# A change to a kernel

A Trainium2 kernel in raw Bass. Each change is traced through the code before it is run; then its result is given, and at the end why.

## The inputs

From the reference program:

~~~python
kernel_name = 'mk_early_fusion_d1_tok_img768_r4_7822e2'
~~~

The reference program's inputs, by name, type and shape:

~~~text
x: float32 [32, 3, 224, 224]
txt: float32 [32, 128, 192]
L0_tok_W_lin: float32 [192, 768]
L0_tok_b_lin: float32 [192]
L0_tok_cls_token: float32 [1, 192]
L0_attn_qkv_w: float32 [3, 192, 192]
L0_attn_c_proj_w: float32 [192, 192]
L0_ffn_shared_gate: float32 [192, 384]
L0_ffn_shared_up: float32 [192, 384]
L0_ffn_shared_down: float32 [384, 192]
L0_ffn_routed_gate: float32 [3, 192, 384]
L0_ffn_routed_up: float32 [3, 192, 384]
L0_ffn_routed_down: float32 [3, 384, 192]
L0_ffn_router_w: float32 [192, 3]
L0_ffn_routing_bias: float32 [3]
~~~

## The kernel

This version passes the check below. Parts that the changes do not touch are left out, as marked.

~~~python
from contextlib import ExitStack
import concourse.bass as bass
from concourse import mybir
F32 = mybir.dt.float32
F32R = mybir.dt.float32r
I32 = mybir.dt.int32
ALU = mybir.AluOpType
ACT = mybir.ActivationFunctionType
AX_X = mybir.AxisListType.X
BATCH, CHANNELS, IMAGE = 32, 3, 224
GRID = 14
PATCH = IMAGE // GRID
PATCH_DIM = CHANNELS * PATCH * PATCH
PATCHES = GRID * GRID
TXT, DIM = 128, 192
HEADS, HEAD_DIM = 12, 16
EXPERTS, INNER = 3, 384
FFNS = EXPERTS + 1
TOKENS = 1 + PATCHES + TXT
LN_EPS, RMS_EPS, ATTN_SCALE = 1e-5, 1.1920928955078125e-07, 0.12
RSQRT_MAGIC = 0x5F3759DF
P = 128
KT = PATCH_DIM // P
TILES = 3
# ... lines 25 to 27 left out
COLS = COLS0 + 2 * P
TILE_AT = [0, COLS0, COLS0 + P]
TILE_COLS = [COLS0, P, P]
QK = 2 * DIM
REST = DIM - P
WIDE = DIM + REST
PAIRS = HEADS // 2
GROUP = 4
GROUPS = HEADS // GROUP
SLOT = 32
P_COLS = COLS + 3 * P
W_QKV, W_PROJ, W_FFN = 0, 3 * DIM, 4 * DIM
# ... lines 40 to 57 stand in the diff
    def at(self, batch, count):
        return self.per_batch * batch + count
def later(batch):
    return not (isinstance(batch, int) and batch == 0)
def build(nc, xp, txt, w_tok, bias, cls, w_a, w_b, w_down, w_router, b_router, rot_cos, rot_sin,
          mask0, mask1, identity, out):
    with ExitStack() as ctx:
        def sb(name, shape, dt=F32):
            return ctx.enter_context(nc.sbuf_tensor(name, shape, dt))
        def signal(name, per_batch):
            return Signal(ctx.enter_context(nc.semaphore(name)), per_batch)
        ident = sb("ident", [P, P])
        bias_rows = sb("bias_rows", [P, DIM])
        router_rows = sb("router_rows", [P, EXPERTS, DIM])
        router_bias = sb("router_bias", [P, EXPERTS])
        cos_t = sb("cos_t", [P, TILES, HEAD_DIM])
        sin_t = sb("sin_t", [P, TILES, HEAD_DIM // 2])
        causal0 = sb("causal0", [REAL0, COLS0])
        causal1 = sb("causal1", [P, P])
        w_tok_s = sb("w_tok_s", [P, KT, DIM])
# ... lines 78 to 80 left out
        w_down_s = sb("w_down_s", [P, UNITS, DIM])
        x_s = sb("x_s", [P, KT, PATCHES])
        h0 = sb("h0", [P, TILES, DIM])
        stats = sb("stats", [P, TILES, 6])
        mean_var = sb("mean_var", [P, TILES, 2])
        rstd = sb("rstd", [P, 4, TILES])
        x_n = sb("x_n", [P, TILES, WIDE])
        xt = sb("xt", [P, 4, COLS], F32R)
        squares = sb("squares", [P, TILES * 2 * HEADS, HEAD_DIM])
        rms = sb("rms", [P, 4, TILES * 2 * HEADS])
        rotated = sb("rotated", [P, TILES * 2 * HEADS, HEAD_DIM])
        crossed = sb("crossed", [P, TILES, 2 * HEADS, HEAD_DIM // 2])
        normed = [sb(f"{a}_normed", [P, TILES * HEADS, HEAD_DIM]) for a in "qk"]
        qk_split = [sb(f"{a}_split", [P, TILES * HEADS, 4, HEAD_DIM], F32R) for a in "qk"]
        v_ones = sb("v_ones", [P, TILES, HEADS, SLOT])
        residual = sb("residual", [P, TILES, DIM])
        qt = sb("qt", [P, PAIRS, COLS], F32R)
        kt = sb("kt", [P, PAIRS, COLS], F32R)
        probs = sb("probs", [P, 2 * GROUP, P_COLS])
        y_cols = sb("y_cols", [P, GROUPS, COLS])
        row_sum = sb("row_sum", [P, TILES, HEADS])
        y_rows = sb("y_rows", [P, TILES, WIDE])
        yt = sb("yt", [P, 4, COLS], F32R)
        h1 = sb("h1", [P, TILES, DIM])
        stats2 = sb("stats2", [P, TILES, 6])
        mean_var2 = sb("mean_var2", [P, TILES, 2])
# ... lines 107 to 113 stand in the diff
        gated = sb("gated", [P, COLS])
        ht = sb("ht", [P, 2, CHUNKS, COLS])
        o = sb("o", [P, TILES, DIM])
        ps = ctx.enter_context(nc.psum_tensor("ps", [P, 8, 512], F32))
        GATE, UP, DOWN = 5, 6, 7
        s_const = ctx.enter_context(nc.semaphore("constants_loaded"))
        RAW = 4
        s_raw = [ctx.enter_context(nc.semaphore(f"raw_weights_{j}_loaded")) for j in range(RAW)]
# ... lines 122 to 132 left out
        qk_turned = signal("qk_turned", 2 * PAIRS)
        score0_done = signal("score0_done", PAIRS)
        score1_done = signal("score1_done", PAIRS)
# ... lines 136 to 146 left out
        squared = signal("squared", 1)
        qk_hi = signal("qk_hi", 2)
        v_kept = signal("v_kept", 2)
        qt_kept = signal("qt_kept", PAIRS)
        exp0_done = signal("exp0_done", PAIRS)
        exp1_done = signal("exp1_done", PAIRS)
# ... lines 153 to 159 left out
        n1_ready = signal("n1_ready", 1)
        xt_lo = signal("xt_lo", 2)
        rot_ready = signal("rot_ready", 2)
        qk_lo = signal("qk_lo", 2)
        kt_kept = signal("kt_kept", PAIRS)
        masked = signal("masked", PAIRS)
        y_ready = signal("y_ready", 1)
        yt_lo = signal("yt_lo", 2)
        h1_ready = signal("h1_ready", 1)
        n2_ready = signal("n2_ready", 1)
        xt2_lo = signal("xt2_lo", 2)
        logit_ready = signal("logit_ready", 1)
        gate_used = signal("gate_used", UNITS)
# ... lines 173 to 179 stand in the diff
            return view.bitcast(F32)
        def hi_lo(a, part):
            first, step = ((0, 2), (0, 3))[a] if part == 0 else ((1, 2), (1, 1))[a]
            return shaped(qk_split[a][:], [[4 * HEAD_DIM, TILES * HEADS], [step * HEAD_DIM, 2], [1, HEAD_DIM]],
                          first * HEAD_DIM)
        piece = W_ALL // RAW
        raw = probs[:, :, :].rearrange("p a b -> p (a b)")
# ... lines 187 to 198 left out
        def _(sp):
# ... lines 200 to 203 left out
            sp.dma_start(h0[REAL0 - 1:REAL0, 0, :], cls).then_inc(s_const, 16)
            sp.dma_start(h0[:, 2, :], txt[0]).then_inc(txt_loaded.sem, 16)
# ... lines 206 to 208 left out
            sp.dma_start(causal0[:], mask0).then_inc(s_const, 16)
            sp.dma_start(causal1[:], mask1).then_inc(s_const, 16)
            sp.dma_start(router_rows[:].rearrange("p e d -> p (e d)"), w_router.partition_broadcast(P)).then_inc(s_const, 16)
# ... lines 212 to 218 left out
            def turn(i, s1, s2, s3):
                b1, b2, b3 = i + 1, i, i - 1
                if s1 and s2:
                    sp.wait_ge(res_kept.sem, res_kept.at(b2, 1))
                    sp.wait_ge(n1_applied.sem, n1_applied.at(b2, 1))
                    sp.dma_start(h0[:, 2, :], txt[b1]).then_inc(txt_loaded.sem, 16)
                if s1 and not (isinstance(i, int) and b1 + 1 >= BATCH):
                    sp.wait_ge(embedded.sem, embedded.at(b1, 2))
                    sp.dma_start(x_s[:], xp[b1 + 1]).then_inc(x_loaded.sem, 16)
                if s3:
                    sp.wait_ge(summed.sem, summed.at(b3, 2 * FFNS))
                    sp.dma_start(out[b3, 1:REAL0, :], o[0:PATCHES0, 0, :]).then_inc(stored.sem, 16)
                    sp.dma_start(out[b3, 0:1, :], o[PATCHES0:REAL0, 0, :]).then_inc(stored.sem, 16)
                    sp.dma_start(out[b3, REAL0:REAL0 + P, :], o[:, 1, :]).then_inc(stored.sem, 16)
                    sp.dma_start(out[b3, REAL0 + P:TOKENS, :], o[:, 2, :]).then_inc(stored.sem, 16)
# ... lines 234 to 243 left out
        def _(pe):
            def mm(dst, lhs, rhs, first, last):
                return nc.tensor.matmul(dst, lhs, rhs, start=first, stop=last)
# ... lines 247 to 263 left out
                mm(dst, wa_lo[:, w], act_t[:, 0, :], False, False)
                mm(dst, wb[:, w], act_t[:, 2, :], False, False)
                return mm(dst, wb[:, w], act_t[:, 3, :], False, True)
            def turn_rows(rows, bank_a, bank_b, done):
                for t in range(TILES):
                    last = turned(ps[:, bank_a, tile_cols(t)], rows[0:TILE_COLS[t], t, 0:P])
                last.then_inc(done.sem, 1)
# ... lines 271 to 277 stand in the diff
                    if later(b):
                        pe.wait_ge(xt2_hi.sem, xt2_hi.at(b - 1, 2))
                    if later(b):
                        pe.wait_ge(xt2_lo.sem, xt2_lo.at(b - 1, 2))
                for n in (2 * m, 2 * m + 1):
                    bank = n % 4
                    if n >= 4:
                        kept = kt_kept if n % 2 else qt_kept
                        pe.wait_ge(kept.sem, kept.at(b, m - 1))
                    for t in range(TILES):
                        r = TILE_COLS[t]
                        heads = slice(t * HEADS + 2 * m, t * HEADS + 2 * m + 2)
                        v = f32(qk_split[n % 2][0:r, heads]).rearrange("p h s d -> p (h s d)")
                        last = turned(ps[:, bank, tile_cols(t)], v)
                    last.then_inc(qk_turned.sem, 1)
            def embed(t, b):
# ... lines 294 to 297 left out
                for j in range(KT):
                    last = mm(ps[0:n, 4, t * DIM:(t + 1) * DIM], x_s[:, j, at:at + n], w_tok_s[:, j, :], j == 0, j == KT - 1)
                last.then_inc(embedded.sem, 1)
            def score(p, b):
                if p == 0:
                    pe.wait_ge(qt_kept.sem, qt_kept.at(b, PAIRS))
                    pe.wait_ge(kt_kept.sem, kt_kept.at(b, PAIRS))
                if p:
                    pe.wait_ge(exp0_done.sem, exp0_done.at(b, p))
                for j in range(2):
                    r = slice(64 * j, 64 * j + 64)
                    last = mm(ps[0:REAL0, j, 0:COLS], kt[r, p, 0:REAL0], qt[r, p, :], True, True)
                last.then_inc(score0_done.sem, 1)
                if p:
                    pe.wait_ge(exp1_done.sem, exp1_done.at(b, p))
                for j in range(2):
                    r = slice(64 * j, 64 * j + 64)
                    mm(ps[:, 2 + j, 0:2 * P], kt[r, p, tile_cols(1)], qt[r, p, TILE_AT[1]:COLS], True, True)
                    last = mm(ps[:, 2 + j, 2 * P:3 * P], kt[r, p, tile_cols(2)], qt[r, p, tile_cols(2)], True, True)
                last.then_inc(score1_done.sem, 1)
            def value(g, b, s1):
                if g == 0:
                    pe.wait_ge(v_kept.sem, v_kept.at(b, 2))
                    if s1:
# ... lines 322 to 326 left out
                for t in range(TILES):
                    k = REAL0 if t == 0 else P
                    at = [0, COLS, COLS + 2 * P][t]
                    for j in range(GROUP):
                        last = mm(ps[SLOT * j:SLOT * j + SLOT, 4, TILE_AT[t]:COLS], v_ones[0:k, t, GROUP * g + j, :],
                                  probs[0:k, base + j, at:at + COLS - TILE_AT[t]], t == 0, t == TILES - 1)
                last.then_inc(value_done.sem, 1)
            def y_to_rows(b, s1):
                pe.wait_ge(y_kept.sem, y_kept.at(b, GROUPS))
                pe.wait_ge(exp0_done.sem, exp0_done.at(b, PAIRS))
                pe.wait_ge(exp1_done.sem, exp1_done.at(b, PAIRS))
                if s1:
                    pe.wait_ge(xt_hi.sem, xt_hi.at(b + 1, 2))
                    pe.wait_ge(xt_lo.sem, xt_lo.at(b + 1, 2))
                for t in range(TILES):
                    for g in range(GROUPS):
                        last = turned(ps[:, t, g * P:(g + 1) * P], y_cols[:, g, row_cols(t)])
                    last.then_inc(y_turned.sem, 1)
            def project_qk(b, s2):
                pe.wait_ge(xt_hi.sem, xt_hi.at(b, 2))
                pe.wait_ge(xt_lo.sem, xt_lo.at(b, 2))
                if s2:
                    if later(b):
# ... lines 350 to 352 left out
            def project_v(b, s2):
                if s2:
                    if later(b):
                        pe.wait_ge(h1_ready.sem, h1_ready.at(b - 1, 1))
                for t in range(TILES):
                    last = split_by_rows(ps[:, 3 + t // 2, (t % 2) * DIM:(t % 2 + 1) * DIM], xt, row_cols(t),
                                         W_QKV + QK, W_QKV + 3 * DIM)
                    if t:
                        last.then_inc(v_done.sem, 1)
            def project_y(b):
                pe.wait_ge(yt_hi.sem, yt_hi.at(b, 2))
                pe.wait_ge(yt_lo.sem, yt_lo.at(b, 2))
                for t in range(TILES):
                    last = split_by_rows(ps[:, 3 + t // 2, (t % 2) * DIM:(t % 2 + 1) * DIM], yt, row_cols(t),
                                         W_PROJ, W_PROJ + DIM)
                    if t:
                        last.then_inc(proj_done.sem, 1)
            def unit(k, b):
# ... lines 371 to 374 left out
                if k or later(b):
                    pe.wait_ge(gate_used.sem, gate_used.at(b, k))
                split_by_cols(ps[:, GATE, 0:COLS], xt2, w).then_inc(gate_done.sem, 1)
                if k or later(b):
                    pe.wait_ge(h_ready.sem, h_ready.at(b, k))
                split_by_cols(ps[:, UP, 0:COLS], xt2, w + INNER).then_inc(up_done.sem, 1)
            def down(n, b):
                e = n // 2
                if n % 2 == 0:
                    pe.wait_ge(h_ready.sem, h_ready.at(b, CHUNKS * (e + 1)))
                if n or later(b):
                    pe.wait_ge(summed.sem, summed.at(b, n))
                for t in ([0, 1] if n % 2 == 0 else [2]):
                    for c in range(CHUNKS):
                        last = mm(ps[:, DOWN, (t % 2) * DIM:(t % 2 + 1) * DIM], ht[:, e % 2, c, row_cols(t)],
                                  w_down_s[:, CHUNKS * e + c, :], c == 0, c == CHUNKS - 1)
# ... lines 391 to 413 stand in the diff
                        project_y(b2)
                    if step == "project_qk" and s1:
# ... lines 416 to 422 stand in the diff
                        turn_rows(x_n2, 3, 4, n2_turned)
                    if step == "unit" and s3:
                        unit(k, b3)
                    if step == "down" and s3:
                        down(k, b3)
            pe.wait_ge(s_const, 16 * 10)
            pe.wait_ge(s_split, 4 * RAW)
# ... lines 430 to 432 left out
        def _(act):
            def copy(dst, src):
                return nc.scalar.activation(dst, src, ACT.Copy)
            def apply_norm(dst, src, coef):
                for t in range(TILES):
                    for a, z in ((0, 0), (P, REST)):
                        last = nc.scalar.activation(dst[:, t, a + z:DIM + z], src[:, t, a:DIM], ACT.Identity,
                                                    bias=coef[:, 3, t:t + 1], scale=coef[:, 0, t:t + 1])
# ... lines 441 to 490 stand in the diff
                                act.wait_ge(value_done.sem, value_done.at(b2 - 1, GROUPS))
                        if k == 4:
                            act.wait_ge(value_done.sem, value_done.at(b2, 1))
                        act.wait_ge(score0_done.sem, score0_done.at(b2, k + 1))
                        nc.scalar.activation(probs[0:REAL0, slot:slot + 2, 0:COLS], ps[0:REAL0, 0:2, 0:COLS],
                                             ACT.Exp, scale=ATTN_SCALE).then_inc(exp0_done.sem, 1)
# ... lines 497 to 529 stand in the diff
                        nc.scalar.activation(tanh_g[:], ps[:, GATE, 0:COLS], ACT.Tanh, scale=0.5).then_inc(tanh_done.sem, 1)
            turns(act, turn)
        @block.vector
# ... lines 533 to 601 stand in the diff
                d0 = probs[0:REAL0, slot:slot + 2, 0:COLS0]
                v.tensor_tensor(d0, d0, shaped(causal0[:], [[0, 2], [1, COLS0]]), ALU.mult)
                dve.wait_ge(exp1_done.sem, exp1_done.at(b, p + 1))
# ... lines 605 to 636 stand in the diff
                dve.wait_ge(tanh_done.sem, tanh_done.at(b, k + 1))
                v.scalar_tensor_tensor(out=gated[:], in0=tanh_g[:], scalar=1.0, in1=ps[:, GATE, 0:COLS],
                                       op0=ALU.add, op1=ALU.mult).then_inc(gate_used.sem, 1)
                dve.wait_ge(up_done.sem, up_done.at(b, k + 1))
# ... lines 641 to 647 stand in the diff
                    if later(b):
                        dve.wait_ge(stored.sem, stored.at(b - 1, 64))
                tiles = [0, 1] if n % 2 == 0 else [2]
                if e:
                    dve.wait_ge(summed.sem, summed.at(b, n - 1))
                for t in tiles:
                    d = ps[:, DOWN, (t % 2) * DIM:(t % 2 + 1) * DIM]
                    if e == 0:
                        last = v.tensor_tensor(o[:, t, :], d, h1[:, t, :], ALU.add)
                    else:
                        last = v.scalar_tensor_tensor(out=o[:, t, :], in0=d, scalar=route[:, 6, t, e - 1:e],
                                                      in1=o[:, t, :], op0=ALU.mult, op1=ALU.add)
                last.then_inc(summed.sem, 1)
# ... lines 661 to 698 stand in the diff
                                                   yr[:, :, first:HEADS, 0:HEAD_DIM],
# ... lines 700 to 708 stand in the diff
                            last = v.tensor_tensor(h1[:, 2 * h:2 * h + n, :],
# ... lines 710 to 728 stand in the diff
            v.memset(v_ones[:], 1.0)
            for j in range(RAW):
                w = slice(j * piece, (j + 1) * piece)
                dve.wait_ge(s_raw[j], 32)
                v.tensor_copy(wa_hi[:, w], raw_a[j]).then_inc(s_split, 1)
                v.tensor_copy(wb[:, w], raw_b[j]).then_inc(s_split, 1)
                dve.wait_ge(s_split, 4 * j + 2)
                v.tensor_tensor(wa_lo[:, w], raw_a[j], f32(wa_hi[:, w]), ALU.subtract).then_inc(s_split, 1)
                v.tensor_tensor(wb[REST:P, w], raw_b[j][REST:P], f32(wb[REST:P, w]), ALU.subtract).then_inc(s_split, 1)
            dve.wait_ge(s_down, 16)
            v.tensor_scalar(w_down_s[:], w_down_s[:], 0.5, None, ALU.mult).then_inc(s_halve, 1)
# ... lines 740 to 742 left out
def kernel(x, txt, L0_tok_W_lin, L0_tok_b_lin, L0_tok_cls_token, L0_attn_qkv_w, L0_attn_c_proj_w,
# ... lines 744 to 751 left out
    w_tok = np.asarray(L0_tok_W_lin).T.reshape(KT, P, DIM).transpose(1, 0, 2)
    qkv = np.asarray(L0_attn_qkv_w).transpose(2, 0, 1).reshape(DIM, 3 * DIM)
# ... lines 754 to 759 left out
    w_down = downs.reshape(UNITS, P, DIM).transpose(1, 0, 2)
    row = np.arange(P)
    pos = np.stack([np.where(row < PATCHES0, row + 1, 0), REAL0 + row, REAL0 + P + row], axis=1).astype(np.float32)
    freqs = (np.float32(1.0 / 1024.0) ** np.linspace(0.0, 1.0, HEAD_DIM // 4, dtype=np.float32)).astype(np.float32)
# ... lines 764 to 769 left out
    mask0 = (p0[:REAL0, None] <= p0[None, :]).astype(np.float32)
    mask1 = np.triu(np.ones((P, P), np.float32))
    sent = {
        "xp": xp, "txt": txt, "w_tok": w_tok, "bias": np.asarray(L0_tok_b_lin).reshape(1, DIM),
        "cls": np.asarray(L0_tok_cls_token), "w_a": w_a, "w_b": w_b, "w_down": w_down,
        "w_router": np.asarray(L0_ffn_router_w).T.reshape(1, EXPERTS * DIM),
        "b_router": np.asarray(L0_ffn_routing_bias).reshape(1, EXPERTS),
        "rot_cos": rot_cos, "rot_sin": rot_sin, "mask0": mask0, "mask1": mask1,
# ... lines 778 to 787 left out
    out = nc.dram_tensor("out_0", (BATCH, TOKENS, DIM), F32, kind="ExternalOutput").ap()
# ... lines 789 to 791 left out
~~~

## The check

Each version is built for the chip and then run in the instruction-level simulator with its race detector on. The run must end, and the outputs must be finite and agree with the reference within bounds. A version can fail by a data race, a semaphore race, a deadlock, NaN or inf, wrong values, a read of memory that it has not written, or a refusal by the build. The simulator fills memory that was never written with NaN and refuses most reads of bytes that still belong to an earlier tile.

## Change 1, to the kernel above

~~~diff
--- before.py
+++ after.py
@@ -40,18 +40,27 @@
 W_ALL = W_FFN + FFNS * 2 * INNER
 CHUNKS = INNER // P
 UNITS = FFNS * CHUNKS
-ORDER = [
-    ("residual", 0),
-    ("qk_transpose", 0), ("qk_transpose", 1), ("embed", 0), ("qk_transpose", 2), ("unit", 0),
-    ("qk_transpose", 3), ("embed", 1), ("qk_transpose", 4), ("unit", 1), ("qk_transpose", 5),
-    ("score", 0), ("norm1", 0), ("unit", 2), ("score", 1), ("down", 0), ("score", 2), ("unit", 3),
-    ("down", 1), ("value", 0), ("score", 3), ("unit", 4), ("score", 4), ("value", 1), ("unit", 5),
-    ("score", 5), ("down", 2), ("norm1_transpose", 0), ("unit", 6), ("down", 3), ("value", 2),
-    ("unit", 7), ("y_rows", 0), ("unit", 8), ("y_columns", 0), ("project_qk", 0), ("down", 4),
-    ("project_y", 0), ("norm2", 0), ("unit", 9), ("down", 5), ("rotate", 0), ("project_v", 0),
-    ("unit", 10), ("rotate", 1), ("unit", 11), ("norm2_transpose", 0), ("rotate", 2), ("down", 6),
-    ("down", 7), ("router", 0),
-]
+PE_ORDER = """
+qk_turn0 qk_turn1 embed0 qk_turn2 unit0 qk_turn3 embed1 qk_turn4 unit1 qk_turn5 score0 unit2 score1
+down0 score2 unit3 down1 value0 score3 unit4 score4 value1 unit5 score5 down2 norm1_turn unit6 down3
+value2 unit7 y_to_rows unit8 y_to_cols project_qk down4 project_y unit9 down5 project_v unit10 unit11
+norm2_turn down6 down7
+""".split()
+ACT_ORDER = """
+residual q_keep0 q_keep1 q_keep2 tanh0 q_keep3 q_keep4 tanh1 q_keep5 exp0 tanh2 exp1 exp2 norm1_apply tanh3
+y_keep0 exp3 tanh4 exp4 y_keep1 tanh5 exp5 norm1_hi tanh6 y_keep2 tanh7 tanh8 y_hi square tanh9
+norm2_apply v_keep tanh10 tanh11 norm2_hi qk_hi router_exp
+""".split()
+DVE_ORDER = """
+k_keep0 k_keep1 k_keep2 gate0 k_keep3 h0 k_keep4 gate1 k_keep5 norm1_stats mask0 norm1_newton0 gate2
+norm1_newton1 mask1 norm1_newton2 mask2 sum0 gate3 sum1 mask3 gate4 mask4 gate5 mask5 sum2 norm1_lo gate6
+sum3 gate7 y_rows gate8 y_lo h1 norm2_stats norm2_newton0 sum4 norm2_newton1 gate9 norm2_newton2 sum5
+rms_sum rms_newton0 rms_newton1 gate10 rms_newton2 rotate0 gate11 norm2_lo rotate1 lo_parts sum6 sum7
+router_dot router_pick
+""".split()
+def named(step):
+    name = step.rstrip("0123456789")
+    return (name, int(step[len(name):] or 0)) if name != "h" else (step, 0)
 class Signal:
     def __init__(self, sem, per_batch):
         self.sem, self.per_batch = sem, per_batch
@@ -107,7 +116,7 @@
         rstd2 = sb("rstd2", [P, 4, TILES])
         x_n2 = sb("x_n2", [P, TILES, WIDE])
         xt2 = sb("xt2", [P, 4, COLS], F32R)
-        junk = sb("junk", [P, DIM])
+        junk = sb("junk", [P, TILES, EXPERTS, DIM])
         logit = sb("logit", [P, TILES, EXPERTS])
         route = sb("route", [P, 8, TILES, EXPERTS])
         tanh_g = sb("tanh_g", [P, COLS])
@@ -173,7 +182,7 @@
         h_ready = signal("h_ready", UNITS)
         summed = signal("summed", 2 * FFNS)
         chain1 = signal("chain1", 31)
-        chain2 = signal("chain2", 32)
+        chain2 = signal("chain2", 24)
         def shaped(view, dims, offset=0):
             return bass.AP(view.tensor, view.offset + offset, [list(view.ap[0]), *dims])
         def f32(view):
@@ -271,7 +280,7 @@
                 for t in range(TILES):
                     last = turned(ps[:, bank_b, tile_cols(t)], rows[0:TILE_COLS[t], t, P:WIDE])
                 last.then_inc(done.sem, 1)
-            def qk_transpose(m, b, s1):
+            def qk_turn(m, b):
                 if m == 0:
                     pe.wait_ge(qk_hi.sem, qk_hi.at(b, 2))
                     pe.wait_ge(qk_lo.sem, qk_lo.at(b, 2))
@@ -391,23 +400,24 @@
                 last.then_inc(down_done.sem, 1)
             def turn(i, s1, s2, s3):
                 b1, b2, b3 = i + 1, i, i - 1
-                for step, k in ORDER:
-                    if step == "qk_transpose" and s2:
-                        qk_transpose(k, b2, s1)
+                for name in PE_ORDER:
+                    step, k = named(name)
+                    if step == "qk_turn" and s2:
+                        qk_turn(k, b2)
                     if step == "embed" and s1:
                         embed(k, b1)
                     if step == "score" and s2:
                         score(k, b2)
                     if step == "value" and s2:
                         value(k, b2, s1)
-                    if step == "norm1_transpose" and s1:
+                    if step == "norm1_turn" and s1:
                         pe.wait_ge(n1_applied.sem, n1_applied.at(b1, 1))
                         if s2:
                             pe.wait_ge(exp0_done.sem, exp0_done.at(b2, PAIRS))
                         turn_rows(x_n, 0, 1, n1_turned)
-                    if step == "y_rows" and s2:
+                    if step == "y_to_rows" and s2:
                         y_to_rows(b2, s1)
-                    if step == "y_columns" and s2:
+                    if step == "y_to_cols" and s2:
                         pe.wait_ge(y_ready.sem, y_ready.at(b2, 1))
                         turn_rows(y_rows, 3, 4, yt_turned)
                     if step == "project_y" and s2:
@@ -416,7 +426,7 @@
                         project_qk(b1, s2)
                     if step == "project_v" and s1:
                         project_v(b1, s2)
-                    if step == "norm2_transpose" and s2:
+                    if step == "norm2_turn" and s2:
                         pe.wait_ge(n2_applied.sem, n2_applied.at(b2, 1))
                         if s1:
                             pe.wait_ge(v_kept.sem, v_kept.at(b1, 2))
@@ -441,50 +451,51 @@
                 return last
             def turn(i, s1, s2, s3):
                 b1, b2, b3 = i + 1, i, i - 1
-                for step, k in ORDER:
+                for name in ACT_ORDER:
+                    step, k = named(name)
                     if step == "residual" and s2:
                         act.wait_ge(h0_ready.sem, h0_ready.at(b2, 2))
                         act.wait_ge(txt_loaded.sem, txt_loaded.at(b2, 16))
                         if later(b2):
                             act.wait_ge(h1_ready.sem, h1_ready.at(b2 - 1, 1))
                         copy(residual[:], h0[:]).then_inc(res_kept.sem, 1)
-                    if step == "norm1" and s1:
+                    if step == "norm1_apply" and s1:
                         act.wait_ge(n1_ready.sem, n1_ready.at(b1, 1))
                         if later(b1):
                             act.wait_ge(n1_turned.sem, n1_turned.at(b1 - 1, 2))
                         apply_norm(x_n, h0, rstd).then_inc(n1_applied.sem, 1)
-                    if step == "norm1_transpose" and s1:
+                    if step == "norm1_hi" and s1:
                         if later(b1):
                             act.wait_ge(v_done.sem, v_done.at(b1 - 1, 2))
                         for h in range(2):
                             act.wait_ge(n1_turned.sem, n1_turned.at(b1, h + 1))
                             copy(xt[:, 2 * h, :], ps[:, h, 0:COLS]).then_inc(xt_hi.sem, 1)
-                    if step == "project_qk" and s1:
+                    if step == "square" and s1:
                         act.wait_ge(qk_done.sem, qk_done.at(b1, TILES))
                         sq = squares[:].rearrange("p (t h) d -> p t (h d)", t=TILES)
                         nc.scalar.activation(sq, ps[:, 0:TILES, 0:QK], ACT.Square,
                                              scale=HEAD_DIM ** -0.5).then_inc(squared.sem, 1)
-                    if step == "project_v" and s1:
+                    if step == "v_keep" and s1:
                         if later(b1):
                             act.wait_ge(value_done.sem, value_done.at(b1 - 1, GROUPS))
                         for h, n in enumerate((2, 1)):
                             act.wait_ge(v_done.sem, v_done.at(b1, h + 1))
                             copy(v_ones[:, 2 * h:2 * h + n, :, 0:HEAD_DIM],
                                  ps[:, 3 + h, 0:n * DIM].rearrange("p (t h d) -> p t h d", t=n, h=HEADS)).then_inc(v_kept.sem, 1)
-                    if step == "rotate" and k == 2 and s1:
+                    if step == "qk_hi" and s1:
                         act.wait_ge(rot_ready.sem, rot_ready.at(b1, 2))
                         if later(b1):
                             act.wait_ge(qk_turned.sem, qk_turned.at(b1 - 1, 2 * PAIRS))
                         for a in range(2):
                             x = shaped(normed[a][:], [[HEAD_DIM, TILES * HEADS], [0, 2], [1, HEAD_DIM]])
                             copy(hi_lo(a, 0), x).then_inc(qk_hi.sem, 1)
-                    if step == "qk_transpose" and s2:
+                    if step == "q_keep" and s2:
                         if k == 0:
                             if later(b2):
                                 act.wait_ge(score1_done.sem, score1_done.at(b2 - 1, PAIRS))
                         act.wait_ge(qk_turned.sem, qk_turned.at(b2, 2 * k + 1))
                         copy(qt[:, k, :], ps[:, (2 * k) % 4, 0:COLS]).then_inc(qt_kept.sem, 1)
-                    if step == "score" and s2:
+                    if step == "exp" and s2:
                         slot = (2 * k) % (2 * GROUP)
                         if k == 0:
                             if later(b2):
@@ -497,33 +508,33 @@
                         act.wait_ge(score1_done.sem, score1_done.at(b2, k + 1))
                         nc.scalar.activation(probs[:, slot:slot + 2, COLS:P_COLS], ps[:, 2:4, 0:3 * P],
                                              ACT.Exp, scale=ATTN_SCALE).then_inc(exp1_done.sem, 1)
-                    if step == "value" and s2:
+                    if step == "y_keep" and s2:
                         if k == 0:
                             if later(b2):
                                 act.wait_ge(y_turned.sem, y_turned.at(b2 - 1, TILES))
                         act.wait_ge(value_done.sem, value_done.at(b2, k + 1))
                         copy(y_cols[:, k, :], ps[:, 4, 0:COLS]).then_inc(y_kept.sem, 1)
-                    if step == "y_columns" and s2:
+                    if step == "y_hi" and s2:
                         if later(b2):
                             act.wait_ge(proj_done.sem, proj_done.at(b2 - 1, 2))
                         for h in range(2):
                             act.wait_ge(yt_turned.sem, yt_turned.at(b2, h + 1))
                             copy(yt[:, 2 * h, :], ps[:, 3 + h, 0:COLS]).then_inc(yt_hi.sem, 1)
-                    if step == "norm2" and s2:
+                    if step == "norm2_apply" and s2:
                         act.wait_ge(n2_ready.sem, n2_ready.at(b2, 1))
                         if later(b2):
                             act.wait_ge(n2_turned.sem, n2_turned.at(b2 - 1, 2))
                         apply_norm(x_n2, h1, rstd2).then_inc(n2_applied.sem, 1)
-                    if step == "norm2_transpose" and s2:
+                    if step == "norm2_hi" and s2:
                         if s3:
                             act.wait_ge(up_done.sem, up_done.at(b3, UNITS))
                         for h in range(2):
                             act.wait_ge(n2_turned.sem, n2_turned.at(b2, h + 1))
                             copy(xt2[:, 2 * h, :], ps[:, 3 + h, 0:COLS]).then_inc(xt2_hi.sem, 1)
-                    if step == "router" and s2:
+                    if step == "router_exp" and s2:
                         act.wait_ge(logit_ready.sem, logit_ready.at(b2, 1))
                         nc.scalar.activation(route[:, 0], logit[:], ACT.Exp, scale=-1.0).then_inc(exp_logit.sem, 1)
-                    if step == "unit" and s3:
+                    if step == "tanh" and s3:
                         act.wait_ge(gate_done.sem, gate_done.at(b3, k + 1))
                         if k or later(b3):
                             act.wait_ge(gate_used.sem, gate_used.at(b3, k))
@@ -533,69 +544,91 @@
         def _(dve):
             v = nc.vector
             steps = {chain1: 0, chain2: 0}
-            def link(chain, b, instruction):
+            def link(chain, instruction):
+                steps[chain] += 1
                 instruction.then_inc(chain.sem, 1)
-                steps[chain] += 1
-                dve.wait_ge(chain.sem, chain.at(b, steps[chain]))
-            def rsqrt(chain, b, x, y, tmp):
-                link(chain, b, v.tensor_scalar(y.bitcast(I32), x.bitcast(I32), 1, None, ALU.logical_shift_right))
-                link(chain, b, v.tensor_scalar(y.bitcast(I32), y.bitcast(I32), -1.0, float(RSQRT_MAGIC), ALU.mult, ALU.add))
-                for _ in range(3):
-                    link(chain, b, v.tensor_tensor(tmp, y, y, ALU.mult))
-                    link(chain, b, v.scalar_tensor_tensor(out=tmp, in0=tmp, scalar=-0.5, in1=x, op0=ALU.mult, op1=ALU.mult))
-                    link(chain, b, v.scalar_tensor_tensor(out=y, in0=tmp, scalar=1.5, in1=y, op0=ALU.add, op1=ALU.mult))
-            def norm_stats(chain, b, rows, st, mv, coef, ready):
+            def chained(chain, b):
+                if steps[chain] or later(b):
+                    dve.wait_ge(chain.sem, chain.at(b, steps[chain]))
+            def rsqrt_step(part, chain, b, x, y, tmp):
+                if part == 0:
+                    chained(chain, b)
+                    link(chain, v.tensor_scalar(y.bitcast(I32), x.bitcast(I32), 1, None, ALU.logical_shift_right))
+                    chained(chain, b)
+                    link(chain, v.tensor_scalar(y.bitcast(I32), y.bitcast(I32), -1.0, float(RSQRT_MAGIC), ALU.mult, ALU.add))
+                chained(chain, b)
+                link(chain, v.tensor_tensor(tmp, y, y, ALU.mult))
+                chained(chain, b)
+                link(chain, v.scalar_tensor_tensor(out=tmp, in0=tmp, scalar=-0.5, in1=x, op0=ALU.mult, op1=ALU.mult))
+                chained(chain, b)
+                link(chain, v.scalar_tensor_tensor(out=y, in0=tmp, scalar=1.5, in1=y, op0=ALU.add, op1=ALU.mult))
+            def norm_stats(chain, b, rows, st, mv, coef):
                 for t in range(TILES):
                     last = v.bn_stats(st[:, t, :], rows[:, t, :])
-                link(chain, b, last)
+                link(chain, last)
+                chained(chain, b)
                 v.tensor_copy(coef[:, 2, 0:1], st[:, 0, 0:1])
                 for t in range(TILES):
                     last = v.bn_aggr(mv[:, t, :], st[:, t, :])
-                link(chain, b, last)
-                link(chain, b, v.tensor_scalar(coef[:, 1, :], mv[:, :, 1], LN_EPS, None, ALU.add))
-                rsqrt(chain, b, coef[:, 1, :], coef[:, 0, :], coef[:, 2, :])
-                v.scalar_tensor_tensor(out=coef[:, 3, :], in0=mv[:, :, 0], scalar=-1.0, in1=coef[:, 0, :],
-                                       op0=ALU.mult, op1=ALU.mult).then_inc(ready.sem, 1)
+                link(chain, last)
+                chained(chain, b)
+                link(chain, v.tensor_scalar(coef[:, 1, :], mv[:, :, 1], LN_EPS, None, ALU.add))
+            def norm_newton(part, chain, b, mv, coef, ready):
+                rsqrt_step(part, chain, b, coef[:, 1, :], coef[:, 0, :], coef[:, 2, :])
+                if part == 2:
+                    chained(chain, b)
+                    v.scalar_tensor_tensor(out=coef[:, 3, :], in0=mv[:, :, 0], scalar=-1.0, in1=coef[:, 0, :],
+                                           op0=ALU.mult, op1=ALU.mult).then_inc(ready.sem, 1)
             def keep_low(dst, src_bank, hi, hi_signal, b, lo_signal):
                 for h in range(2):
                     dve.wait_ge(hi_signal.sem, hi_signal.at(b, h + 1))
                     v.tensor_tensor(dst[:, 2 * h + 1, :], ps[:, src_bank + h, 0:COLS], f32(dst[:, 2 * h, :]),
                                     ALU.subtract).then_inc(lo_signal.sem, 1)
-            def rotate(part, b, s2):
+            def rms_sum(b):
+                dve.wait_ge(squared.sem, squared.at(b, 1))
+                chained(chain1, b)
+                link(chain1, v.tensor_reduce(rms[:, 1, :], squares[:], AX_X, ALU.add))
+                chained(chain1, b)
+                link(chain1, v.tensor_scalar(rms[:, 1, :], rms[:, 1, :], RMS_EPS, None, ALU.add))
+            quarter, half = HEAD_DIM // 4, HEAD_DIM // 2
+            def rotate(part, b):
                 bank = ps[:, 0:TILES, 0:QK].rearrange("p t (h d) -> p t h d", h=2 * HEADS)
                 rot = rotated[:].rearrange("p (t h) d -> p t h d", t=TILES)
-                quarter, half = HEAD_DIM // 4, HEAD_DIM // 2
                 if part == 0:
                     dve.wait_ge(squared.sem, squared.at(b, 1))
-                    link(chain1, b, v.tensor_reduce(rms[:, 1, :], squares[:], AX_X, ALU.add))
-                    link(chain1, b, v.tensor_scalar(rms[:, 1, :], rms[:, 1, :], RMS_EPS, None, ALU.add))
-                    rsqrt(chain1, b, rms[:, 1, :], rms[:, 0, :], rms[:, 2, :])
-                if part == 1:
+                    chained(chain1, b)
                     c = shaped(cos_t[:], [[HEAD_DIM, TILES], [0, 2 * HEADS], [1, HEAD_DIM]])
                     v.tensor_tensor(rot, bank, c, ALU.mult)
                     for a in range(2):
                         s = shaped(sin_t[:, :, a * quarter:(a + 1) * quarter], [[half, TILES], [0, 2 * HEADS], [1, quarter]])
                         last = v.tensor_tensor(crossed[:, :, :, a * quarter:(a + 1) * quarter],
                                                bank[:, :, :, half * (1 - a):half * (1 - a) + quarter], s, ALU.mult)
-                    link(chain1, b, last)
+                    link(chain1, last)
+                if part == 1:
                     r = shaped(rotated[:], [[HEAD_DIM, TILES * 2 * HEADS], [half, 2], [1, quarter]])
                     cr = crossed[:].rearrange("p t h (a d) -> p (t h) a d", a=2)
-                    link(chain1, b, v.tensor_tensor(r, r, cr, ALU.add))
+                    chained(chain1, b)
+                    link(chain1, v.tensor_tensor(r, r, cr, ALU.add))
                     if later(b):
                         dve.wait_ge(qk_hi.sem, qk_hi.at(b - 1, 2))
+                    chained(chain1, b)
                     for a in range(2):
                         x = shaped(rotated[:], [[QK, TILES], [HEAD_DIM, HEADS], [1, HEAD_DIM]], a * DIM)
                         scale = shaped(rms[:, 0, :], [[2 * HEADS, TILES], [1, HEADS], [0, HEAD_DIM]], a * HEADS)
                         y = normed[a][:].rearrange("p (t h) d -> p t h d", t=TILES)
-                        v.tensor_tensor(y, x, scale, ALU.mult).then_inc(rot_ready.sem, 1)
-                if part == 2:
-                    if later(b):
-                        dve.wait_ge(qk_turned.sem, qk_turned.at(b - 1, 2 * PAIRS))
-                    for a in range(2):
-                        dve.wait_ge(qk_hi.sem, qk_hi.at(b, a + 1))
-                        hi, lo = f32(hi_lo(a, 0)), hi_lo(a, 1)
-                        link(chain1, b, v.tensor_tensor(lo[:, :, 0], normed[a][:], hi[:, :, 0], ALU.subtract))
-                        v.tensor_copy(lo[:, :, 1], f32(lo[:, :, 0])).then_inc(qk_lo.sem, 1)
+                        last = v.tensor_tensor(y, x, scale, ALU.mult)
+                        last.then_inc(rot_ready.sem, 1)
+            def lo_parts(b):
+                if later(b):
+                    dve.wait_ge(qk_turned.sem, qk_turned.at(b - 1, 2 * PAIRS))
+                for a in range(2):
+                    dve.wait_ge(qk_hi.sem, qk_hi.at(b, a + 1))
+                    hi, lo = f32(hi_lo(a, 0)), hi_lo(a, 1)
+                    link(chain1, v.tensor_tensor(lo[:, :, 0], normed[a][:], hi[:, :, 0], ALU.subtract))
+                for a in range(2):
+                    lo = hi_lo(a, 1)
+                    chained(chain1, b)
+                    v.tensor_copy(lo[:, :, 1], f32(lo[:, :, 0])).then_inc(qk_lo.sem, 1)
             def mask(p, b):
                 slot = (2 * p) % (2 * GROUP)
                 dve.wait_ge(exp0_done.sem, exp0_done.at(b, p + 1))
@@ -605,32 +638,43 @@
                 d1 = probs[:, slot:slot + 2, COLS:P_COLS]
                 d1 = shaped(d1, [[P_COLS, 2], [2 * P, 2], [1, P]])
                 v.tensor_tensor(d1, d1, shaped(causal1[:], [[0, 2], [0, 2], [1, P]]), ALU.mult).then_inc(masked.sem, 1)
-            def router(b):
+            def router_dot(b):
                 dve.wait_ge(n2_applied.sem, n2_applied.at(b, 1))
+                chained(chain2, b)
                 for t in range(TILES):
                     for e in range(EXPERTS):
-                        link(chain2, b, v.tensor_tensor_reduce(junk[:], x_n2[:, t, 0:DIM], router_rows[:, e, :], 1.0, 0.0,
-                                                               ALU.mult, ALU.add, route[:, 1, t, e:e + 1]))
+                        last = v.tensor_tensor_reduce(junk[:, t, e, :], x_n2[:, t, 0:DIM], router_rows[:, e, :], 1.0, 0.0,
+                                                      ALU.mult, ALU.add, route[:, 1, t, e:e + 1])
+                link(chain2, last)
                 bias3 = shaped(router_bias[:], [[0, TILES], [1, EXPERTS]])
+                chained(chain2, b)
                 v.tensor_tensor(logit[:], route[:, 1], bias3, ALU.add).then_inc(logit_ready.sem, 1)
+            def router_pick(b):
                 dve.wait_ge(exp_logit.sem, exp_logit.at(b, 1))
-                link(chain2, b, v.tensor_scalar(route[:, 1], route[:, 0], 1.0, None, ALU.add))
-                link(chain2, b, v.reciprocal(route[:, 2], route[:, 1]))
+                link(chain2, v.tensor_scalar(route[:, 1], route[:, 0], 1.0, None, ALU.add))
+                chained(chain2, b)
+                link(chain2, v.reciprocal(route[:, 2], route[:, 1]))
                 s = [route[:, 2, :, e] for e in range(EXPERTS)]
                 keep = [route[:, 3, :, e] for e in range(EXPERTS)]
                 m = [route[:, 4, :, e] for e in range(EXPERTS)]
+                chained(chain2, b)
                 v.tensor_tensor(m[0], s[1], s[2], ALU.min)
                 v.tensor_tensor(m[1], s[1], s[0], ALU.is_gt)
                 v.tensor_tensor(m[2], s[0], s[1], ALU.min)
-                link(chain2, b, v.tensor_tensor(keep[1], s[1], s[2], ALU.is_ge))
+                link(chain2, v.tensor_tensor(keep[1], s[1], s[2], ALU.is_ge))
+                chained(chain2, b)
                 v.tensor_tensor(keep[0], s[0], m[0], ALU.is_ge)
                 v.tensor_tensor(keep[1], keep[1], m[1], ALU.max)
-                link(chain2, b, v.tensor_tensor(keep[2], s[2], m[2], ALU.is_gt))
-                link(chain2, b, v.tensor_tensor(route[:, 5], route[:, 2], route[:, 3], ALU.mult))
-                link(chain2, b, v.tensor_reduce(route[:, 4, :, 0], route[:, 5], AX_X, ALU.add))
-                link(chain2, b, v.reciprocal(route[:, 4, :, 1], route[:, 4, :, 0]))
+                link(chain2, v.tensor_tensor(keep[2], s[2], m[2], ALU.is_gt))
+                chained(chain2, b)
+                link(chain2, v.tensor_tensor(route[:, 5], route[:, 2], route[:, 3], ALU.mult))
+                chained(chain2, b)
+                link(chain2, v.tensor_reduce(route[:, 4, :, 0], route[:, 5], AX_X, ALU.add))
+                chained(chain2, b)
+                link(chain2, v.reciprocal(route[:, 4, :, 1], route[:, 4, :, 0]))
                 total = shaped(route[:, 4, :, 1:2], [[EXPERTS, TILES], [0, EXPERTS]])
-                link(chain2, b, v.tensor_tensor(route[:, 6], route[:, 5], total, ALU.mult))
+                chained(chain2, b)
+                link(chain2, v.tensor_tensor(route[:, 6], route[:, 5], total, ALU.mult))
             def unit(k, b):
                 if k or later(b):
                     dve.wait_ge(h_ready.sem, h_ready.at(b, k))
@@ -641,7 +685,7 @@
                 dve.wait_ge(gate_used.sem, gate_used.at(b, k + 1))
                 v.tensor_tensor(ht[:, (k // CHUNKS) % 2, k % CHUNKS, :], gated[:], ps[:, UP, 0:COLS],
                                 ALU.mult).then_inc(h_ready.sem, 1)
-            def down(n, b):
+            def sum_up(n, b):
                 e = n // 2
                 dve.wait_ge(down_done.sem, down_done.at(b, n + 1))
                 if n == 0:
@@ -661,38 +705,48 @@
             def turn(i, s1, s2, s3):
                 b1, b2, b3 = i + 1, i, i - 1
                 steps[chain1] = steps[chain2] = 0
-                for step, k in ORDER:
-                    if step == "qk_transpose" and s2:
+                for name in DVE_ORDER:
+                    step, k = named(name)
+                    if step == "k_keep" and s2:
                         if k == 0:
                             if later(b2):
                                 dve.wait_ge(score1_done.sem, score1_done.at(b2 - 1, PAIRS))
                         dve.wait_ge(qk_turned.sem, qk_turned.at(b2, 2 * k + 2))
                         v.tensor_copy(kt[:, k, :], ps[:, (2 * k + 1) % 4, 0:COLS]).then_inc(kt_kept.sem, 1)
-                    if step == "embed" and k == 1 and s1:
+                    if step == "h0" and s1:
                         dve.wait_ge(embedded.sem, embedded.at(b1, 2))
                         if s2:
                             dve.wait_ge(res_kept.sem, res_kept.at(b2, 1))
                         for t, n in enumerate((PATCHES0, P)):
                             v.tensor_tensor(h0[0:n, t, :], ps[0:n, 4, t * DIM:(t + 1) * DIM], bias_rows[0:n, :],
                                             ALU.add).then_inc(h0_ready.sem, 1)
-                    if step == "norm1" and s1:
+                    if step == "norm1_stats" and s1:
                         dve.wait_ge(txt_loaded.sem, txt_loaded.at(b1, 16))
                         dve.wait_ge(h0_ready.sem, h0_ready.at(b1, 2))
                         if later(b1):
                             dve.wait_ge(n1_applied.sem, n1_applied.at(b1 - 1, 1))
-                        norm_stats(chain1, b1, h0, stats, mean_var, rstd, n1_ready)
-                    if step == "norm1_transpose" and s1:
+                        norm_stats(chain1, b1, h0, stats, mean_var, rstd)
+                    if step == "norm1_newton" and s1:
+                        norm_newton(k, chain1, b1, mean_var, rstd, n1_ready)
+                    if step == "norm1_lo" and s1:
                         keep_low(xt, 0, None, xt_hi, b1, xt_lo)
+                    if step == "rms_sum" and s1:
+                        rms_sum(b1)
+                    if step == "rms_newton" and s1:
+                        rsqrt_step(k, chain1, b1, rms[:, 1, :], rms[:, 0, :], rms[:, 2, :])
                     if step == "rotate" and s1:
-                        rotate(k, b1, s2)
-                    if step == "score" and s2:
+                        rotate(k, b1)
+                    if step == "lo_parts" and s1:
+                        lo_parts(b1)
+                    if step == "mask" and s2:
                         mask(k, b2)
                     if step == "y_rows" and s2:
                         dve.wait_ge(y_turned.sem, y_turned.at(b2, TILES))
                         yr = ps[:, 0:TILES, 0:QK].rearrange("p t (h s) -> p t h s", h=HEADS)
-                        link(chain2, b2, v.reciprocal(row_sum[:], yr[:, :, :, HEAD_DIM]))
+                        link(chain2, v.reciprocal(row_sum[:], yr[:, :, :, HEAD_DIM]))
                         if later(b2):
                             dve.wait_ge(yt_turned.sem, yt_turned.at(b2 - 1, 2))
+                        chained(chain2, b2)
                         for at, first in ((0, 0), (DIM, P // HEAD_DIM)):
                             n = HEADS - first
                             last = v.tensor_tensor(shaped(y_rows[:], [[WIDE, TILES], [HEAD_DIM, n], [1, HEAD_DIM]], at),
@@ -700,9 +754,9 @@
                                                    shaped(row_sum[:], [[HEADS, TILES], [1, n], [0, HEAD_DIM]], first),
                                                    ALU.mult)
                         last.then_inc(y_ready.sem, 1)
-                    if step == "y_columns" and s2:
+                    if step == "y_lo" and s2:
                         keep_low(yt, 3, None, yt_hi, b2, yt_lo)
-                    if step == "project_y" and s2:
+                    if step == "h1" and s2:
                         for h, n in enumerate((2, 1)):
                             dve.wait_ge(proj_done.sem, proj_done.at(b2, h + 1))
                             dve.wait_ge(res_kept.sem, res_kept.at(b2, 1))
@@ -710,19 +764,23 @@
                                                    ps[:, 3 + h, 0:n * DIM].rearrange("p (t d) -> p t d", t=n),
                                                    residual[:, 2 * h:2 * h + n, :], ALU.add)
                         last.then_inc(h1_ready.sem, 1)
-                    if step == "norm2" and s2:
+                    if step == "norm2_stats" and s2:
                         dve.wait_ge(h1_ready.sem, h1_ready.at(b2, 1))
                         if later(b2):
                             dve.wait_ge(n2_applied.sem, n2_applied.at(b2 - 1, 1))
-                        norm_stats(chain2, b2, h1, stats2, mean_var2, rstd2, n2_ready)
-                    if step == "norm2_transpose" and s2:
+                        norm_stats(chain2, b2, h1, stats2, mean_var2, rstd2)
+                    if step == "norm2_newton" and s2:
+                        norm_newton(k, chain2, b2, mean_var2, rstd2, n2_ready)
+                    if step == "norm2_lo" and s2:
                         keep_low(xt2, 3, None, xt2_hi, b2, xt2_lo)
-                    if step == "router" and s2:
-                        router(b2)
-                    if step == "unit" and s3:
+                    if step == "router_dot" and s2:
+                        router_dot(b2)
+                    if step == "router_pick" and s2:
+                        router_pick(b2)
+                    if step == "gate" and s3:
                         unit(k, b3)
-                    if step == "down" and s3:
-                        down(k, b3)
+                    if step == "sum" and s3:
+                        sum_up(k, b3)
                 assert not s1 or steps[chain1] == chain1.per_batch, steps[chain1]
                 assert not s2 or steps[chain2] == chain2.per_batch, steps[chain2]
             v.memset(h0[:], 0.0).then_inc(s_clear, 1)
~~~

### Trace

1. The hunks, in order:
   - `ORDER` becomes `PE_ORDER`, `ACT_ORDER` and `DVE_ORDER`, plus `named`.
   - `junk` grows from [P, 192] to [P, 3, 3, 192].
   - `chain2` goes from 32 to 24 per batch.
   - PE steps are renamed, and `qk_turn` drops an argument.
   - ACT steps are renamed; `norm1_apply` and `norm2_apply` move later.
   - On DVE, `link` loses its wait and `chained` waits instead. Norm, rsqrt, rotate and router are split; `lo_parts` is reshaped.
   - The DVE turn loop interleaves these parts with gates, masks and sums.

2. Names. `named("h0")` strips to "h" and returns ("h0", 0); "h1" gives ("h1", 0). "norm1_newton2" gives ("norm1_newton", 2), and "norm1_stats" has no trailing digit, so k = 0. Each name in the lists meets an `if` in its engine's loop. All 12 gates, 8 sums, 6 masks and 12 tanhs are present.

3. Chain1 count against 31. `norm_stats` links 3 times. Newton 0 links 5, and parts 1 and 2 link 3 each, giving 14. `rms_sum` adds 2 (16), the rms Newton parts 11 (27), rotate0 one (28), rotate1 one (29), `lo_parts` two (31). This matches.

4. Chain2 count against 24. `y_rows` 1, norm2 14 (15), `router_dot` 1 (16). `router_pick` links the add, reciprocal, keep[1], keep[2], product, reduce, reciprocal and product: 8, giving 24. Both asserts hold, and batch b+1 begins at 24(b+1).

5. Can a chain wait be met by the wrong increments? Each wait equals the total issued so far, and only DVE increments the chains. The Trainium skill's TensorE page calls the VectorE queue strict FIFO. At `lo_parts`, increments 30 and 31 are both outstanding, but the wait asks for 31b+31, which needs both. For batch 0 with zero steps no wait is emitted. This is not ambiguous.

6. On DVE, a same-engine read-after-write needs a wait or an explicit drain; the VectorE page says the DRAIN after every DVE op does not make it safe. The norm: bn_stats link, `chained`, bn_aggr link, `chained`, add-eps link. Newton 0 opens with `chained`, and every later operation has one in front. The final coefficient in part 2 has one too. Gates and masks that fall between do not touch `rstd` or `rstd2`.

7. Rotation. rotate0 links the last cross product; rotate1 calls `chained` before `r + cr`, links, and calls `chained` again before `normed`. That wait also covers `rms[:, 0]` from rms_newton2. In `lo_parts` both subtractions link before either copy, and the copy's wait at 31 covers both. `rot_ready` and `qk_lo` still rise by 2.

8. Router. Nine reduces now run with no waits between them. Do they share a destination? `junk[:, t, e, :]` and `route[:, 1, t, e:e+1]` are distinct nine times. The link on the last one is followed by `chained` before `logit`. `router_pick` rewrites `route[:, 1]` only after `exp_logit`, which follows `logit_ready`, so the earlier read is over. The four m/keep operations write separate columns and are followed by a wait.

9. The last link of `router_pick` has no wait at the turn's end. Does sum2 in the next turn read `route[:, 6]` too early? sum0 and sum1 (e = 0) do not read it. sum2 first runs `dve.wait_ge(summed.sem, summed.at(b, n - 1))`, met by sum0's increment, a later DVE instruction; earlier ones in the in-order queue are done. The passing code relies on the same completion rule, where the last of three bn_stats signals for all three. The gate waits on `h_ready` and `gate_used` in the next turn also come before sum2. The route value is protected.

10. Reuse across turns:
    - `rstd` rewrites follow `n1_applied` of b-1, and `rstd2` rewrites follow `n2_applied` of b-1.
    - `squares` is rewritten by ACT after qk_hi(b-1), which waited `rot_ready`, after `rms_sum`.
    - `h1` is rewritten after sum0 and sum1 have read it and after `router_dot` waited `n2_applied`.
    - `row_sum` is rewritten after many waited DVE signals.

11. Deadlock, first half. The PE order is the old one with the empty steps removed. mask1 needs exp1, and ACT runs tanh2, exp1, exp2, then norm1_apply. norm1_apply needs newton2, which follows mask1 and gate2; gate2 needs tanh2 and up2, and unit2 precedes score1. No cycle. PE down1 waits for sum0, which needs mask2 and down0; PE issues down0 and score2 before it. sum1 follows gate3, and PE issues unit3 before down1. gate4 follows mask3; exp3 precedes tanh4 on ACT. value1 needs masked 4, already given, so y_keep1, tanh5 and exp5 proceed.

12. Deadlock, second half. down3 needs sum2, which stands before norm1_lo. y_rows needs y_to_rows, before unit8 on PE, and gate8 follows. ACT does tanh8 and y_hi, then square; project_qk precedes project_y. down4 needs gates 0 to 8 and sum3, all earlier on DVE. tanh9 precedes norm2_apply, and gate9 precedes norm2_newton2. sum5 needs down5, before project_v. v_keep precedes tanh10, and project_v precedes unit10. norm2_lo follows gate11, as norm2_hi follows tanh11; qk_hi follows norm2_hi, and rotate1 follows norm2_lo. down6 and down7 need sums 5 and 6. All drain.

13. PSUM. rotate0 waits `squared`, so ACT has left banks 0 to 2. PE's next write there, qk_turn, waits `qk_hi` and `qk_lo`. h1 reads banks 3 and 4 before project_v, which waits `h1_ready`; norm2_turn waits `v_kept`. The waits of embed, value, unit and project_qk in lines left out are untouched.

14. `ht`. gate6 reuses the slot read by down0 and down1; sum1 has waited for them. gate9 follows sum3, so the other half is free as well.

15. Space. `junk` grows 6144 bytes per partition. COLS0 is left out; REAL0 is 325 - 256 = 69, so taking COLS near 326, and the three omitted weight tensors at 3840 floats each, the total is about 51,016 floats, 204,064 bytes. The SBUF page gives about 208 KiB usable, 212,992 bytes. Nearly 9 KB is left, and a COLS of 328 would take about 344 bytes of it.

16. Weighing: no fault appears. The riskiest access is sum2's read of `route[:, 6]` after the unwaited final link, closed by the `summed` wait on a later DVE instruction. The remaining risk lies in left-out waits and in a missed cycle between the three lists. A pass is forecast.

Verdict before the run: it passes the check (chance of passing: 88 in 100).

### Result

The version passed the check.

## Why change 1 passed

A near version deadlocked:

~~~text
DeadlockException: Deadlock detected!
simulate(): machine quiescent with 29 timeline(s) still parked — deadlock:
  core 0 I-2031: parked on SemWait { wait: SyncWait { sync_type: semaphore, id: 143, ant_name: Some("n1_ready"), wait_mode: sem_ge_imm, wait_value: Some(2), wait_reg: None }, receive_overhead_ns: 4 }
  core 0 I-2778: parked on SemWait { wait: SyncWait { sync_type: semaphore, id: 134, ant_name: Some("exp0_done"), wait_mode: sem_ge_imm, wait_value: Some(2), wait_reg: None }, receive_overhead_ns: 7 }
[cut]
~~~

From that version to this one:

~~~diff
--- before.py
+++ after.py
@@ -48,5 +48,5 @@
 """.split()
 ACT_ORDER = """
-residual q_keep0 q_keep1 q_keep2 tanh0 q_keep3 q_keep4 tanh1 q_keep5 exp0 tanh2 norm1_apply exp1 exp2 tanh3
+residual q_keep0 q_keep1 q_keep2 tanh0 q_keep3 q_keep4 tanh1 q_keep5 exp0 tanh2 exp1 exp2 norm1_apply tanh3
 y_keep0 exp3 tanh4 exp4 y_keep1 tanh5 exp5 norm1_hi tanh6 y_keep2 tanh7 tanh8 y_hi square tanh9
 norm2_apply v_keep tanh10 tanh11 norm2_hi qk_hi router_exp
~~~

The riskiest point is the order of two in-order lists that wait on each other. `DVE_ORDER` puts `mask1` before `norm1_newton2`, and only part 2 of `norm_newton` increments `n1_ready`. `mask(1, b)` waits `exp0_done.at(b, 2)`, which ACT's `exp1` gives. `norm1_apply` on ACT waits `n1_ready.at(b1, 1)`. So `exp1` must stand before `norm1_apply`, and this version's `exp1 exp2 norm1_apply` keeps that.

The near version had `norm1_apply exp1 exp2`. In the turn with b2 = 0 and b1 = 1, ACT waits for `n1_ready` 1·1 + 1 = 2, DVE waits at `mask1` for `exp0_done` 0·6 + 2 = 2, and `exp1` sits behind ACT's wait. The message shows both values. I-2031 is likely ACT's norm. I-2778 is likely DVE's mask or PE's `score2`, which waits for the same value; the message names no engine.

The rule comes from the code's waits and from the skill's statement that the ScalarE and VectorE queues are strict FIFO. The old shared `ORDER` ran the whole norm, with `n1_ready`, before `("score", 1)` on both engines, so `norm1_apply` could stand before `exp1` there.

Moving waits from `link` to `chained` still leaves one before each dependent read inside the split chains, and the counts reach 31 and 24.

The trace in hindsight. The forecast was right. Step 11 decided it: "norm1_apply needs newton2, which follows mask1 and gate2", with `exp1` and `exp2` ahead of `norm1_apply` on ACT; that is the edge the near version reversed. The recounts agree: 3+5+3+3+2+11+1+1+2 = 31 and 1+14+1+8 = 24, and `junk` grows 6144 bytes. Step 11's "value1 needs masked 4" and step 13's untouched waits rest on left-out lines, and step 15's total rests on a guessed COLS near 326 and omitted tensors. The pass settles the doubts about deadlock and space for this version in the build and simulator. A chip run is not run.

To carry over. When one shared step order is split into a list per engine, and a producer is cut into parts interleaved with other work, follow each wait back through everything queued ahead of its increment on the other engine. Check that none of it needs something queued behind the wait.
